# A change to a kernel

A Trainium2 kernel in raw Bass for eight cores. Each change is traced through the code before it is run; then its result is given, and at the end why.

## The inputs

From the reference program:

~~~python
kernel_name = 'mk_prb_d1_jaxref_2048_4272fd'
def setup_inputs(seed: int = 0):
    np.random.seed(seed)
    _w = jnp.asarray
    def _L0_attn_setup():
        import jax, jax.numpy as jnp
        import numpy as np
        HIDDEN = 2048
        HEADS = 16
        HEAD_DIM = HIDDEN // HEADS
        key = jax.random.key(seed)
        ks = jax.random.split(key, 9)
        B, S = (2, 2048)
        x = jax.random.normal(ks[0], (B, S, HIDDEN), dtype=jnp.float32)
        scale = 1.0 / np.sqrt(HIDDEN)
        Wq = jax.random.normal(ks[1], (HIDDEN, HIDDEN), dtype=jnp.float32) * scale
        Wk = jax.random.normal(ks[2], (HIDDEN, HIDDEN), dtype=jnp.float32) * scale
        Wv = jax.random.normal(ks[3], (HIDDEN, HIDDEN), dtype=jnp.float32) * scale
        Wo = jax.random.normal(ks[4], (HIDDEN, HIDDEN), dtype=jnp.float32) * scale
        bq = jnp.zeros((HIDDEN,), dtype=jnp.float32)
        bk = jnp.zeros((HIDDEN,), dtype=jnp.float32)
        bv = jnp.zeros((HIDDEN,), dtype=jnp.float32)
        bo = jnp.zeros((HIDDEN,), dtype=jnp.float32)
        return {'x': x, 'Wq': Wq, 'bq': bq, 'Wk': Wk, 'bk': bk, 'Wv': Wv, 'bv': bv, 'Wo': Wo, 'bo': bo}
    _L0_attn_in = _L0_attn_setup()
    def _L0_ffn_setup():
        import jax, jax.numpy as jnp
        import numpy as np
        TOP_K = 2
        EPS = 1e-06
        key = jax.random.key(seed)
        ks = jax.random.split(key, 5)
        B, S, D, E = (4, 2048, 2048, 8)
        sd = 1.0 / np.sqrt(D)
        return {'x': jax.random.normal(ks[0], (B, S, D), jnp.float32), 'router_w': jax.random.normal(ks[1], (D, E), jnp.float32) * sd, 'router_b': jnp.zeros((E,), jnp.float32), 'expert_w': jax.random.normal(ks[2], (E, D, D), jnp.float32) * sd, 'expert_b': jnp.zeros((E, D), jnp.float32), 'proj_w': jax.random.normal(ks[3], (D, D), jnp.float32) * sd, 'proj_b': jnp.zeros((D,), jnp.float32), 'norm_w': jnp.ones((D,), jnp.float32)}
    _L0_ffn_in = _L0_ffn_setup()
    _d = {
        "L0_attn_x": _L0_attn_in["x"],
        "L0_attn_Wq": _L0_attn_in["Wq"],
        "L0_attn_bq": _L0_attn_in["bq"],
        "L0_attn_Wk": _L0_attn_in["Wk"],
        "L0_attn_bk": _L0_attn_in["bk"],
        "L0_attn_Wv": _L0_attn_in["Wv"],
        "L0_attn_bv": _L0_attn_in["bv"],
        "L0_attn_Wo": _L0_attn_in["Wo"],
        "L0_attn_bo": _L0_attn_in["bo"],
        "L0_ffn_router_w": _L0_ffn_in["router_w"],
        "L0_ffn_router_b": _L0_ffn_in["router_b"],
        "L0_ffn_expert_w": _L0_ffn_in["expert_w"],
        "L0_ffn_expert_b": _L0_ffn_in["expert_b"],
        "L0_ffn_proj_w": _L0_ffn_in["proj_w"],
        "L0_ffn_proj_b": _L0_ffn_in["proj_b"],
        "L0_ffn_norm_w": _L0_ffn_in["norm_w"],
    }
    _x0 = _d["L0_attn_x"]
    _d["L0_attn_x"] = jax.random.normal(jax.random.fold_in(jax.random.key(seed), 1), (8, 2048, 2048), dtype=_x0.dtype)
    del _x0
    return _d
~~~

## The kernel

This version passes the check below. Parts that the changes do not touch are left out, as marked.

~~~python
import numpy as np
import ml_dtypes
from contextlib import ExitStack
import concourse.bass as bass
import concourse.mybir as mybir
from concourse.bass_utils import run_bass_kernel_spmd
F32 = mybir.dt.float32
BF16 = mybir.dt.bfloat16
I32 = mybir.dt.int32
AF = mybir.ActivationFunctionType
ALU = mybir.AluOpType
AX = mybir.AxisListType
PE = mybir.EngineType.PE
NEG = -1e30
S, D, NH, E, HD = 2048, 2048, 16, 8, 128
NT = S // 128
ND = D // 128
NC4 = D // 512
QSCALE = 1.0 / float(np.sqrt(HD))
EPS_LN, EPS_RMS = 1e-5, 1e-6
NS = (2 * S + E * 127) // 128
NV = NC4 * NT
NG = NV + 2 * NH * NC4
def qk_group(n):
    m = n - NV
    chunk, r = divmod(m, 16)
    return NC4 + chunk, r // 4, r % 4, chunk % 2
def by_vector(n):
    return n >= NV and n % 2 == 0
def evicted(n):
    return sum(1 for m in range(n + 1) if by_vector(m) == by_vector(n))
EVICTED = [evicted(n) for n in range(NG)]
XG_AFTER = {NV + 1 + 3 * s: s for s in range(NS)}
NSTEP = NH * NT
PHASES = NC4
PSTEPS = NSTEP // PHASES
MOE_MM = ND + 1
def step_weight(i):
    return 0.5 + 0.325 * (i + 1)
# ... lines 40 to 59 left out
MOE = moe_schedule()
NM = PHASES * NS
FIN = [[m for m, j in MOE[g] if j == MOE_MM - 1] for g in range(NSTEP + 3)]
BEG_STEP = {m: g for g in range(NSTEP) for m, j in MOE[g] if j == 0}
FIN_STEP = {m: g for g in range(NSTEP) for m in FIN[g]}
for _m in range(2, NM):
    assert BEG_STEP[_m] > FIN_STEP[_m - 2]
def banks(g):
    i = g % NT
    if i >= 8:
        return list(range((i + 4) // 4))
    b = 2 * (i % 2)
    return list(range(b, b + (i + 4) // 4))
BANK_FREE = []
_last = {}
for _g in range(NSTEP):
    BANK_FREE.append(max([_last.get(b, 0) for b in banks(_g)]))
    for b in banks(_g):
        _last[b] = _g + 1
def tgroups(g):
    return 1 if g % NT < 8 else 2
TBASE = [sum(tgroups(x) for x in range(g)) for g in range(NSTEP + 1)]
def second_groups(g):
    return sum(1 for x in range(g) if tgroups(x) == 2)
def build_program():
    nc = bass.Bass("TRN2", target_bir_lowering=False)
    def ext(name, shape, dt=F32):
        return nc.dram_tensor(name, shape, dt, kind="ExternalInput").ap()
    def internal(name, shape, dt):
        return nc.dram_tensor(name, shape, dt, kind="Internal").ap()
    dx = ext("x", [S, D])
# ... lines 91 to 96 left out
    dbo, dpb, dnw = ext("bo", [1, D]), ext("pb", [1, D]), ext("nw", [1, D])
# ... lines 98 to 103 left out
    dout = nc.dram_tensor("out", [S, D], F32, kind="ExternalOutput").ap()
    dxn = internal("xn_rows", [S, D], BF16)
# ... lines 106 to 112 left out
    dcat = internal("cat", [NH, 128, S], BF16)
    dz = internal("z", [S, D], F32)
    es = ExitStack()
    def sb(name, shape, dt, where=es, **kw):
        return where.enter_context(nc.sbuf_tensor(name, shape, dt, **kw))
    def ps(name, shape, dt, where):
        return where.enter_context(nc.psum_tensor(name, shape, dt))
# ... lines 120 to 126 left out
    epsr = sb("epsr", [128, 1], F32)
# ... lines 128 to 136 left out
    rrec = sb("rrec", [128, 2], F32)
    ssq = sb("ssq", [128, 2], F32)
    lnv = sb("lnv", [128, 2], F32)
    rstd = sb("rstd", [128, 2], F32)
    es_x = ExitStack()
    xnT = sb("xnT", [128, ND * S], BF16, es_x, side="right")
    xt = [sb(f"xt{i}", [128, D], F32, es_x, side="right") for i in range(2)]
    xn = [sb(f"xn{i}", [128, D], BF16, es_x, side="right") for i in range(2)]
# ... lines 145 to 152 left out
    def rt(name, n, dt=F32):
        return sb("r_" + name, [128, n], dt, es_x, side="right")
# ... lines 155 to 168 left out
    psG = [ps(f"psG{i}", [128, 512], F32, es_p) for i in range(5)]
    es_p.close()
    es_s.close()
    es_x.close()
    es_w = ExitStack()
    W = [sb(f"W{j}", [128, E * 512], BF16, es_w, side="right") for j in range(ND)]
    es_a = ExitStack()
    qt = [sb(f"qt{i}", [128, S], BF16, es_a) for i in range(2)]
    kt = [sb(f"kt{i}", [128, S], BF16, es_a) for i in range(2)]
    vt = [sb(f"vt{i}", [128, S], BF16, es_a) for i in range(2)]
    xgt = [sb(f"xgt{i}", [128, D], BF16, es_a) for i in range(3)]
    pr = [sb(f"pr{i}", [128, S], BF16, es_a) for i in range(2)]
    pt = [sb(f"pt{i}", [128, ND * 256], BF16, es_a) for i in range(2)]
    th = [sb(f"th{i}", [128, 512], F32, es_a) for i in range(2)]
    ys = [sb(f"ys{i}", [128, 512], BF16, es_a) for i in range(3)]
    ot = [sb(f"ot{i}", [128, 256], BF16, es_a) for i in range(2)]
    ebs = [sb(f"ebs{i}", [128, 512], BF16, es_a) for i in range(2)]
    es_q = ExitStack()
    psS = ps("psS", [128, 2048], F32, es_q)
    psP = ps("psP", [128, 1024], BF16, es_q)
    psO = ps("psO", [128, 512], F32, es_q)
    psM = [ps(f"psM{i}", [128, 512], F32, es_q) for i in range(2)]
    es_q.close()
    es_a.close()
    es_e = ExitStack()
    y1 = [sb(f"y1{i}", [128, D], BF16, es_e) for i in range(2)]
    y2 = [sb(f"y2{i}", [128, D], BF16, es_e) for i in range(2)]
    tmp = sb("tmp", [128, D], F32, es_e)
    comb = sb("comb", [128, D], BF16, es_e)
    cT = [sb(f"cT{i}", [128, D], BF16, es_e) for i in range(2)]
    yb = [sb(f"yb{i}", [128, D], F32, es_e) for i in range(2)]
    junk = sb("junk", [128, D], BF16, es_e)
    nwb = sb("nwb", [128, D], BF16, es_e)
    pbb = sb("pbb", [128, D], BF16, es_e)
    es_e.close()
    es_f = ExitStack()
    cat = [sb(f"cat{i}", [128, NH * 256], BF16, es_f) for i in range(2)]
    xf = [sb(f"xf{i}", [128, D], F32, es_f) for i in range(2)]
    zf = [sb(f"zf{i}", [128, D], F32, es_f) for i in range(2)]
    bob = sb("bob", [128, D], BF16, es_f)
    es_f.close()
    es_r = ExitStack()
    psC = [ps(f"psC{i}", [128, 1024], BF16, es_r) for i in range(2)]
    psE = [ps(f"psE{i}", [128, 512], F32, es_r) for i in range(6)]
    es_r.close()
    def sem(name):
        return es.enter_context(nc.semaphore(name))
# ... lines 216 to 220 left out
    d_po = [sem(f"d_po{c}") for c in range(2)]
    d_W = [sem(f"d_W{j}") for j in range(ND)]
    d_q = [sem(f"d_q{i}") for i in range(2)]
    d_k = [sem(f"d_k{i}") for i in range(2)]
    d_v = [sem(f"d_v{i}") for i in range(2)]
    d_xgt = [sem(f"d_xgt{i}") for i in range(3)]
    d_eb = [sem(f"d_eb{i}") for i in range(2)]
    d_y1 = [sem(f"d_y1{i}") for i in range(2)]
    d_y2 = [sem(f"d_y2{i}") for i in range(2)]
    d_yb = [sem(f"d_yb{i}") for i in range(2)]
    d_nw, d_pb, d_bo = sem("d_nw"), sem("d_pb"), sem("d_bo")
    d_cat = [sem(f"d_cat{i}") for i in range(2)]
    d_xf = [sem(f"d_xf{i}") for i in range(2)]
    d_zf = [sem(f"d_zf{i}") for i in range(2)]
    s_xn = [sem(f"s_xn{i}") for i in range(2)]
    s_tok = sem("s_tok")
    s_g = [sem(f"s_g{i}") for i in range(4)]
    s_xg = [sem(f"s_xg{i}") for i in range(2)]
    s_y = [sem(f"s_y{i}") for i in range(3)]
    s_ot = [sem(f"s_ot{i}") for i in range(2)]
    s_z = [sem(f"s_z{i}") for i in range(2)]
    s_out = [sem(f"s_out{i}") for i in range(2)]
    p_xT, p_rt, p_g = sem("p_xT"), sem("p_rt"), sem("p_g")
    p_rank, p_xg = sem("p_rank"), sem("p_xg")
    p_s, p_t, p_pv, p_moe, p_w = sem("p_s"), sem("p_t"), sem("p_pv"), sem("p_moe"), sem("p_w")
    p_c, p_prj, p_o = sem("p_c"), sem("p_prj"), sem("p_o")
    v_ms, v_bn, v_bmu, v_xT, v_dd = sem("v_ms"), sem("v_bn"), sem("v_bmu"), sem("v_xT"), sem("v_dd")
    v_sel, v_slot, v_eo, v_g, v_xg = sem("v_sel"), sem("v_slot"), sem("v_eo"), sem("v_g"), sem("v_xg")
    v_max, v_sc, v_pt, v_y = sem("v_max"), sem("v_sc"), sem("v_pt"), sem("v_y")
    v_comb, v_c, v_prj, v_z, v_out = sem("v_comb"), sem("v_c"), sem("v_prj"), sem("v_z"), sem("v_out")
    a_rs, a_xn, a_xT, a_ex, a_g, a_xg = (sem("a_rs"), sem("a_xn"), sem("a_xT"), sem("a_ex"), sem("a_g"),
                                         sem("a_xg"))
    a_exp, a_th, a_pt, a_o = sem("a_exp"), sem("a_th"), sem("a_pt"), sem("a_o")
    a_tmp, a_c, a_ssq, a_rstd = sem("a_tmp"), sem("a_c"), sem("a_ssq"), sem("a_rstd")
    g_eb, g_y0, g_zx = sem("g_eb"), sem("g_y0"), sem("g_zx")
    def g_sem(n):
        return v_g if by_vector(n) else a_g
    def xnT8(jg, t):
        return xnT.ap().rearrange("p (j t) -> p j t", j=ND)[:, jg * 8:(jg + 1) * 8, t * 128:(t + 1) * 128]
    def three(ap, n):
        return ap.rearrange("p (a b) -> p a b", b=n)
    def pw_rows(j, c):
        return W[j // 2][:, (j % 2) * D + c * 512:(j % 2) * D + (c + 1) * 512]
    def wo_rows(j, c):
        return W[8 + j // 2][:, (j % 2) * D + c * 512:(j % 2) * D + (c + 1) * 512]
    def sync_program(q):
        q.dma_start(out=xt[0][:], in_=dx[0:128, :]).then_inc(d_x[0], 16)
        q.dma_start(out=cb[:], in_=dcb).then_inc(d_c, 16)
        q.dma_start(out=xt[1][:], in_=dx[128:256, :]).then_inc(d_x[1], 16)
        q.dma_start(out=cf[:], in_=dcf).then_inc(d_c, 16)
        q.dma_start(out=cols[:], in_=dcols).then_inc(d_c, 16)
        q.dma_start(out=tokc[:], in_=dtokc).then_inc(d_c, 16)
        q.dma_start(out=s_rb[:], in_=drb.partition_broadcast(128)).then_inc(d_c, 16)
        q.wait_ge(v_ms, 3)
        q.dma_start(out=dtok.rearrange("(p s) o -> p (s o)", p=128), in_=zero[:, 0:NS]).then_inc(d_tz, 16)
        def group_store(n):
            q.wait_ge(g_sem(n), EVICTED[n])
            if n < NV:
                c, t = divmod(n, NT)
                to = dv[t * 128:(t + 1) * 128, c * 512:(c + 1) * 512]
            else:
                chunk, hl, nk, key = qk_group(n)
                h = (chunk - NC4) // 2 * 4 + hl
                to = dqk[key * NH + h, :, nk * 512:(nk + 1) * 512]
            q.dma_start(out=to, in_=gst[n % 4][:]).then_inc(s_g[n % 4], 16)
        for t in range(NT):
            q.wait_ge(a_xn, t + 1)
            if t + 2 < NT:
                q.dma_start(out=xt[t % 2][:], in_=dx[(t + 2) * 128:(t + 3) * 128, :]).then_inc(d_x[t % 2], 16)
            q.dma_start(out=dxn[t * 128:(t + 1) * 128, :], in_=xn[t % 2][:]).then_inc(s_xn[t % 2], 16)
            if t >= 2:
                group_store(t - 2)
        group_store(NT - 2)
        for n in range(NT - 1, NG):
# ... lines 295 to 304 left out
            if n == NV + 80:
# ... lines 306 to 309 left out
                for j in range(8, ND):
                    q.dma_start(out=W[j][:], in_=dwb[j]).then_inc(d_W[j], 16)
        for r in range(4):
            q.wait_ge(s_g[r], 16 * NG // 4)
        for r in range(2):
            q.wait_ge(s_xg[r], 16 * ((NS + 1 - r) // 2))
        def head_load(h):
            b = h % 2
            q.dma_start(out=qt[b][:], in_=dqk[h]).then_inc(d_q[b], 16)
            q.dma_start(out=kt[b][:], in_=dqk[NH + h]).then_inc(d_k[b], 16)
            q.dma_start(out=three(vt[b].ap(), 128),
                        in_=dv[:, h * 128:(h + 1) * 128].rearrange("(t p) d -> p t d", p=128)
                        ).then_inc(d_v[b], 16)
        def xg_load(m):
            q.dma_start(out=xgt[m % 3][:], in_=dxg[m % NS]).then_inc(d_xgt[m % 3], 16)
        head_load(0)
        for j in range(8):
            q.dma_start(out=W[j][:], in_=dwb[j]).then_inc(d_W[j], 16)
        head_load(1)
        for m in range(3):
            xg_load(m)
        for g in range(NSTEP + 3):
            ph, st = divmod(g, PSTEPS)
            if g >= 1:
                for m in FIN[g - 1]:
                    q.wait_ge(v_y, m + 1)
                    s, c = m % NS, m // NS
                    q.dma_start(out=dy[s * 128:(s + 1) * 128, c * 512:(c + 1) * 512], in_=ys[m % 3][:]
                                ).then_inc(s_y[m % 3], 16)
            if g >= 3 and (g - 3) % 2 == 1:
                k = (g - 3) // 2
                h, a = divmod(k, 8)
                q.wait_ge(a_o, k + 1)
                q.dma_start(out=dcat[h, :, a * 256:(a + 1) * 256], in_=ot[k % 2][:]).then_inc(s_ot[k % 2], 16)
            if st == 0 and 0 < ph < PHASES:
                q.wait_ge(d_pc[ph], 16 * ND)
                for j in range(ND):
                    q.wait_ge(p_w, ph * ND - ND + j + 1)
                    q.dma_start(out=W[j][:], in_=dwb[ph * ND + j]).then_inc(d_W[j], 16)
            for m in FIN[g]:
                if m + 3 < NM:
                    q.wait_ge(p_moe, m + 1)
                    xg_load(m + 3)
            if g % NT == 4 and 1 <= g // NT < NH - 1:
                h = g // NT + 1
                q.wait_ge(p_s, (h - 1) * NT)
                q.wait_ge(p_pv, (h - 1) * 8)
                head_load(h)
            if g == FIN_STEP[NM - 1]:
                q.wait_ge(d_po[0], 16 * 8)
                q.wait_ge(d_po[1], 16 * 8)
                for j in range(ND):
                    q.wait_ge(p_w, PHASES * ND - ND + j + 1)
                    q.dma_start(out=W[j][:], in_=dpo[j]).then_inc(d_W[j], 16)
        for t in range(NT):
            q.wait_ge(v_z, t + 1)
            q.dma_start(out=dz[t * 128:(t + 1) * 128, :], in_=yb[t % 2][:]).then_inc(s_z[t % 2], 16)
            if t == NT - 2:
                q.wait_ge(p_c, 2 * NT)
                q.wait_ge(s_ot[0], 16 * NH * 4)
                q.wait_ge(s_ot[1], 16 * NH * 4)
                for b in range(2):
                    q.dma_start(out=three(cat[b].ap(), 256),
                                in_=dcat[:, :, b * 256:(b + 1) * 256].rearrange("h d t -> d h t")
                                ).then_inc(d_cat[b], 16)
        q.wait_ge(s_z[0], 16 * NT // 2)
        q.wait_ge(s_z[1], 16 * NT // 2)
        for t in range(NT):
            if t >= 2:
                q.wait_ge(s_out[t % 2], 16 * (t // 2))
            q.dma_start(out=xf[t % 2][:], in_=dx[t * 128:(t + 1) * 128, :]).then_inc(d_xf[t % 2], 16)
            q.dma_start(out=zf[t % 2][:], in_=dz[t * 128:(t + 1) * 128, :]).then_inc(d_zf[t % 2], 16)
            if t % 2 == 0 and 1 <= t // 2 < 7:
                b = t // 2 + 1
                q.wait_ge(p_o, 8 * NC4 // 4 * 0 + (t // 2) * 2 * NC4)
                q.dma_start(out=three(cat[b % 2].ap(), 256),
                            in_=dcat[:, :, b * 256:(b + 1) * 256].rearrange("h d t -> d h t")
                            ).then_inc(d_cat[b % 2], 16)
            if t >= 1:
                q.wait_ge(v_out, t * NC4)
                q.dma_start(out=dout[(t - 1) * 128:t * 128, :], in_=zf[(t - 1) % 2][:]
                            ).then_inc(s_out[(t - 1) % 2], 16)
        q.wait_ge(v_out, NT * NC4)
        q.dma_start(out=dout[(NT - 1) * 128:, :], in_=zf[(NT - 1) % 2][:]).then_inc(s_out[(NT - 1) % 2], 16)
        q.wait_ge(s_out[0], 16 * NT // 2)
        q.wait_ge(s_out[1], 16 * NT // 2)
    def pool_program(q):
        pieces = iter([(dwb[k], dew[k], d_pc[k // ND]) for k in range(NC4 * ND)]
                      + [(dpo[k], dpw[k], d_po[0]) for k in range(8)]
                      + [(dpo[8 + k], dwo[k], d_po[1]) for k in range(8)])
        def precast(n):
            for _ in range(n):
                to, of, done = next(pieces, (None, None, None))
                if to is not None:
                    q.dma_start(out=to, in_=of).then_inc(done, 16)
        def weights(n):
            if n >= 3:
                q.wait_ge(p_g, 16 * (n - 2))
            of = dwv[n] if n < NC4 else dwqk[n - NC4]
            q.dma_start(out=wr[n % 3][:], in_=of).then_inc(d_wr[n % 3], 16)
        def gather(s):
            if s >= 2:
                q.wait_ge(p_xg, 2 * (s - 1))
            q.indirect_dma_start(out=xgr[s % 2][:], out_offset=None, in_=dxn[:, :],
                                 in_offset=bass.IndirectOffsetOnAxis(ap=idx[:, s:s + 1], axis=0)
                                 ).then_inc(d_xgr[s % 2], 16)
# ... lines 416 to 421 left out
        q.wait_ge(a_xn, NT)
        precast(3)
        q.wait_ge(d_c, 16 * 5)
        q.wait_ge(d_tz, 16)
        q.wait_ge(v_slot, 1)
        for t in range(NT):
            for sl in (sl1, sl2):
                q.indirect_dma_start(out=dtok, out_offset=bass.IndirectOffsetOnAxis(ap=sl[:, t:t + 1], axis=0),
                                     in_=tokc[:, t:t + 1], in_offset=None).then_inc(s_tok, 16)
        precast(5)
        weights(3)
        precast(5)
        weights(4)
        precast(3)
        weights(5)
        q.wait_ge(s_xn[0], 16 * NT // 2)
        q.wait_ge(s_xn[1], 16 * NT // 2)
        q.wait_ge(d_idx, 16)
        for k in range(8):
            for s in range(5 * k, min(5 * k + 5, NS)):
                gather(s)
                precast(1)
            if 6 + k < 12:
                weights(6 + k)
        precast(80)
        for r in range(4):
            q.wait_ge(s_g[r], 16 * NG // 4)
        for r in range(2):
            q.wait_ge(s_xg[r], 16 * ((NS + 1 - r) // 2))
        for b in range(2):
            q.memset(ebs[b][:], 0.0)
        q.drain()
        for c in range(NC4):
            if c >= 2:
                q.wait_ge(p_moe, (c - 1) * NS)
            q.dma_start(out=ebs[c % 2][0:E, :], in_=deb[:, c * 512:(c + 1) * 512]).then_inc(d_eb[c % 2], 16)
        for r in range(3):
            q.wait_ge(s_y[r], 16 * ((NM + 2 - r) // 3))
        q.wait_ge(s_ot[0], 16 * NH * 4)
        q.wait_ge(s_ot[1], 16 * NH * 4)
        def rows(t):
            for y, d_y, sl in ((y1, d_y1, sl1), (y2, d_y2, sl2)):
                q.indirect_dma_start(out=y[t % 2][:], out_offset=None, in_=dy[:, :],
                                     in_offset=bass.IndirectOffsetOnAxis(ap=sl[:, t:t + 1], axis=0)
                                     ).then_inc(d_y[t % 2], 16)
        def residual(t):
            q.dma_start(out=yb[t % 2][:], in_=dxn[t * 128:(t + 1) * 128, :]).then_inc(d_yb[t % 2], 16)
        rows(0)
        residual(0)
        rows(1)
        q.dma_start(out=pbb[:], in_=dpb.partition_broadcast(128)).then_inc(d_pb, 16)
        q.dma_start(out=nwb[:], in_=dnw.partition_broadcast(128)).then_inc(d_nw, 16)
        residual(1)
        q.wait_ge(d_pb, 16)
        for t in range(NT):
            q.wait_ge(d_yb[t % 2], 16 * (t // 2 + 1))
            q.tensor_tensor(yb[t % 2][:], yb[t % 2][:], pbb[:], ALU.add).then_inc(g_y0, 1)
            if t + 2 < NT:
                q.wait_ge(v_comb, t + 1)
                rows(t + 2)
            if 1 <= t < NT - 1:
                q.wait_ge(s_z[(t - 1) % 2], 16 * ((t - 1) // 2 + 1))
                residual(t + 1)
        q.wait_ge(s_z[0], 16 * NT // 2)
        q.wait_ge(s_z[1], 16 * NT // 2)
        q.wait_ge(a_rstd, NT)
        q.dma_start(out=bob[:], in_=dbo.partition_broadcast(128)).then_inc(d_bo, 16)
        q.wait_ge(d_bo, 16)
        for t in range(NT):
            q.wait_ge(d_xf[t % 2], 16 * (t // 2 + 1))
            q.wait_ge(d_zf[t % 2], 16 * (t // 2 + 1))
            q.tensor_tensor(zf[t % 2][:], zf[t % 2][:], bob[:], ALU.add)
            q.drain()
            q.tensor_tensor(zf[t % 2][:], zf[t % 2][:], xf[t % 2][:], ALU.add).then_inc(g_zx, 1)
    def pe_program(q):
        q.wait_ge(d_c, 16 * 5)
        def transpose8(to, of, jg):
            for u in range(8):
                j = jg * 8 + u
                mm = q.transpose(to[:, u * 128:(u + 1) * 128], of[:, j * 128:(j + 1) * 128], ident)
            return mm
        def xn_transposes(t):
            q.wait_ge(a_xn, t + 1)
            for jg in range(2):
                if t:
                    q.wait_ge(v_xT if jg == 0 else a_xT, t)
                transpose8(psT[jg], xn[t % 2], jg).then_inc(p_xT, 1)
        def begin_group(n):
            if n >= 5:
                q.wait_ge(g_sem(n - 5), EVICTED[n - 5])
        def v_group(n):
            c, t = divmod(n, NT)
            begin_group(n)
            for j in range(ND):
                mm = q.matmul(psG[n % 5][:, :], xnT[:, j * S + t * 128:j * S + (t + 1) * 128],
                              wr[c % 3][:, j * 512:(j + 1) * 512], start=j == 0, stop=j == ND - 1)
            mm.then_inc(p_g, 1)
# ... lines 519 to 563 left out
        def load_expert(m):
            place[m] = nc.values_load(eoff[0:1, m % NS:m % NS + 1], engines=[PE], min_val=0,
                                      max_val=(E - 1) * 512,
                                      skip_runtime_bounds_check_because="seven is the largest expert kept")
        def moe(units):
            for m, j in units:
# ... lines 570 to 579 left out
                if s == 0 and j < ND:
                    q.wait_ge(d_W[j], 16 * (ph + 1))
                if j == ND:
                    if s == 0:
# ... lines 584 to 626 left out
        def values(k):
# ... lines 628 to 632 left out
            if k:
                q.wait_ge(a_o, k)
            if a == 0:
                q.wait_ge(d_v[h % 2], 16 * (h // 2 + 1))
# ... lines 637 to 642 left out
        for g in range(NSTEP + 2):
# ... lines 644 to 656 left out
            else:
                moe(u[n // 3:])
        q.wait_ge(a_o, NSTEP // 2)
        q.wait_ge(v_y, NM)
        def comb_transposes(t):
            q.wait_ge(v_comb, t + 1)
            for jg in range(2):
                if t:
                    q.wait_ge(v_c if jg == 0 else a_c, t)
                transpose8(psC[jg], comb, jg).then_inc(p_c, 1)
        comb_transposes(0)
        for j in range(8):
            q.wait_ge(d_W[j], 16 * (PHASES + 1))
        for t in range(NT):
            if t + 1 < NT:
                comb_transposes(t + 1)
            q.wait_ge(v_c, t + 1)
            q.wait_ge(a_c, t + 1)
            for c in range(NC4):
                n = t * NC4 + c
                if n >= 6:
                    q.wait_ge(v_prj, n - 5)
                for j in range(ND):
                    mm = q.matmul(psE[n % 6][:, :], cT[t % 2][:, j * 128:(j + 1) * 128], pw_rows(j, c),
                                  start=j == 0, stop=j == ND - 1)
                mm.then_inc(p_prj, 1)
        for j in range(8, ND):
            q.wait_ge(d_W[j], 16 * (PHASES + 1))
        for t in range(NT):
            if t % 2 == 0:
                q.wait_ge(d_cat[t // 2 % 2], 16 * (t // 4 + 1))
            for c in range(NC4):
                n = NT * NC4 + t * NC4 + c
                if n - 6 < NT * NC4:
                    q.wait_ge(v_prj, n - 5)
                else:
                    q.wait_ge(v_out, n - 5 - NT * NC4)
                for j in range(ND):
                    mm = q.matmul(psE[n % 6][:, :],
                                  cat[t // 2 % 2][:, j * 256 + (t % 2) * 128:j * 256 + (t % 2 + 1) * 128],
                                  wo_rows(j, c), start=j == 0, stop=j == ND - 1)
                mm.then_inc(p_o, 1)
    def vector_program(q):
        q.memset(epsc[:], EPS_LN).then_inc(v_ms, 1)
        q.memset(epsr[:], EPS_RMS).then_inc(v_ms, 1)
        q.memset(zero[:], 0).then_inc(v_ms, 1)
        q.wait_ge(d_c, 16 * 5)
        q.tensor_scalar_mul(bqs[:], cols[:, 0:NH], QSCALE)
        def xT_out(t):
            q.wait_ge(p_xT, 2 * t + 1)
            q.tensor_copy(xnT8(0, t), three(psT[0].ap(), 128)).then_inc(v_xT, 1)
        for t in range(NT):
            b = t % 2
# ... lines 710 to 720 left out
        xT_out(NT - 1)
        def wide(ap):
            return ap.unsqueeze(2).to_broadcast([128, NT, E])
        def across(ap):
            return ap.unsqueeze(1).to_broadcast([128, NT, E])
        def pick(of, mx, oh):
            q.tensor_reduce(mx[:], three(of[:], E), AX.X, ALU.max)
            q.drain()
            q.tensor_tensor(three(eq[:], E), three(of[:], E), wide(mx[:]), ALU.is_equal)
            q.drain()
            q.tensor_tensor(three(cc[:], E), three(eq[:], E), across(c_w8), ALU.mult)
            q.drain()
            q.tensor_reduce(rr[:], three(cc[:], E), AX.X, ALU.max)
            q.drain()
            q.tensor_tensor(three(oh[:], E), three(cc[:], E), wide(rr[:]), ALU.is_equal)
            q.drain()
# ... lines 737 to 742 left out
        pick(l2, mx2, oh2)
        q.tensor_tensor(msel[:], oh1[:], oh2[:], ALU.add).then_inc(v_sel, 1)
        q.tensor_tensor(dd[:], mx2[:], mx1[:], ALU.subtract).then_inc(v_dd, 1)
        q.memset(acc[:, 0:E], 0.0)
# ... lines 747 to 812 left out
        for g in range(NSTEP + 2):
# ... lines 814 to 826 left out
            if 1 <= g <= NSTEP:
# ... lines 828 to 832 left out
                q.tensor_copy(three(pt[k % 2].ap(), 256)[:, 0:n, r * 128:(r + 1) * 128],
                              three(psP[:, 0:n * 128], 128)).then_inc(v_pt, 1)
            if g < NSTEP:
                b = g % 2
# ... lines 837 to 841 left out
        def combine(t):
            q.wait_ge(a_tmp, t + 1)
            q.wait_ge(d_y2[t % 2], 16 * (t // 2 + 1))
            if t:
                q.wait_ge(p_c, 2 * t)
            q.scalar_tensor_tensor(comb[:], y2[t % 2][:], wt2[:, t:t + 1], tmp[:], ALU.mult, ALU.add
                                   ).then_inc(v_comb, 1)
            q.wait_ge(p_c, 2 * t + 1)
            if t >= 2:
                q.wait_ge(p_prj, (t - 1) * NC4)
            q.tensor_copy(cT[t % 2][:, 0:1024], psC[0][:]).then_inc(v_c, 1)
        combine(0)
        q.wait_ge(d_nw, 16)
        for t in range(NT):
            if t + 1 < NT:
                combine(t + 1)
            q.wait_ge(g_y0, t + 1)
            for c in range(NC4):
                n = t * NC4 + c
                q.wait_ge(p_prj, n + 1)
                q.tensor_tensor(yb[t % 2][:, c * 512:(c + 1) * 512], yb[t % 2][:, c * 512:(c + 1) * 512],
                                psE[n % 6][:, :], ALU.add).then_inc(v_prj, 1)
            q.wait_ge(a_rstd, t + 1)
            q.drain()
            q.scalar_tensor_tensor(yb[t % 2][:], yb[t % 2][:], rstd[:, t % 2:t % 2 + 1], nwb[:], ALU.mult, ALU.mult
                                   ).then_inc(v_z, 1)
        for t in range(NT):
            q.wait_ge(g_zx, t + 1)
            for c in range(NC4):
                n = NT * NC4 + t * NC4 + c
                q.wait_ge(p_o, t * NC4 + c + 1)
                q.tensor_tensor(zf[t % 2][:, c * 512:(c + 1) * 512], zf[t % 2][:, c * 512:(c + 1) * 512],
                                psE[n % 6][:, :], ALU.add).then_inc(v_out, 1)
    def scalar_program(q):
        def xT_out(t):
            q.wait_ge(p_xT, 2 * t + 2)
            q.copy(xnT8(1, t), three(psT[1].ap(), 128)).then_inc(a_xT, 1)
        def v_out(n):
            q.wait_ge(p_g, n + 1)
            if n >= 4:
                q.wait_ge(s_g[n % 4], 16 * (n // 4))
            q.copy(gst[n % 4][:], psG[n % 5][:, :]).then_inc(a_g, 1)
        q.wait_ge(v_ms, 2)
        for t in range(NT):
# ... lines 886 to 888 left out
            q.drain()
            q.activation(rsig[:, b:b + 1], lnv[:, b:b + 1], AF.Exp, scale=-0.5).then_inc(a_rs, 1)
            if t:
                xT_out(t - 1)
# ... lines 893 to 903 left out
        q.wait_ge(v_dd, 1)
        q.activation(ex[:], dd[:], AF.Exp).then_inc(a_ex, 1)
        for n in range(NT, NG):
            if n < NV:
                v_out(n)
            elif not by_vector(n):
# ... lines 910 to 912 left out
                q.wait_ge(s_g[n % 4], 16 * (n // 4))
                bias = cols[:, NH + h:NH + h + 1] if key else bqs[:, h:h + 1]
                q.activation(gst[n % 4][:], psG[n % 5][:, :], AF.Identity, bias=bias,
                             scale=1.0 if key else QSCALE).then_inc(a_g, 1)
            if n in XG_AFTER:
                s = XG_AFTER[n]
                q.wait_ge(p_xg, 2 * s + 2)
                if s >= 2:
                    q.wait_ge(s_xg[s % 2], 16 * (s // 2))
                q.copy(xgst[s % 2][:, 1024:2048], psT[1][:]).then_inc(a_xg, 1)
        for g in range(NSTEP + 2):
            i = g % NT
            if g:
                for m in FIN[g - 1]:
                    q.wait_ge(p_moe, m + 1)
                    if m >= 2:
                        q.wait_ge(v_y, m - 1)
                    q.activation(th[m % 2][:], psM[m % 2][:, :], AF.Tanh, scale=0.5).then_inc(a_th, 1)
            if g < NSTEP:
                b = g % 2
                o = banks(g)[0] * 512
                q.wait_ge(v_max, g + 1)
                if g >= 2:
                    q.wait_ge(p_t, TBASE[g - 1])
                q.activation(pr[b][:, 0:(i + 1) * 128], psS[:, o:o + (i + 1) * 128], AF.Exp, bias=nmax[:, b:b + 1],
                             accum_out=rsum[:, b:b + 1]).then_inc(a_exp, 1)
            if 1 <= g <= NSTEP and tgroups(g - 1) == 2:
                k, r = divmod(g - 1, 2)
                n = (g - 1) % NT + 1 - 8
                q.wait_ge(p_t, TBASE[g - 1] + 2)
                if k >= 2 and r == 0:
                    q.wait_ge(p_pv, k - 1)
                q.copy(three(pt[k % 2].ap(), 256)[:, 8:8 + n, r * 128:(r + 1) * 128],
                       three(psP[:, 0:n * 128], 128)).then_inc(a_pt, 1)
            if g >= 2 and (g - 2) % 2 == 1:
                k = (g - 2) // 2
                h = k // 8
                q.wait_ge(p_pv, k + 1)
                if k >= 2:
                    q.wait_ge(s_ot[k % 2], 16 * (k // 2))
                q.activation(ot[k % 2][:], psO[:, 0:256], AF.Identity, bias=cols[:, 2 * NH + h:2 * NH + h + 1]
                             ).then_inc(a_o, 1)
        def scaled(t):
            q.wait_ge(d_y1[t % 2], 16 * (t // 2 + 1))
            if t:
                q.wait_ge(v_comb, t)
            q.activation(tmp[:], y1[t % 2][:], AF.Copy, scale=wt1[:, t:t + 1]).then_inc(a_tmp, 1)
            q.wait_ge(p_c, 2 * t + 2)
            if t >= 2:
                q.wait_ge(p_prj, (t - 1) * NC4)
            q.copy(cT[t % 2][:, 1024:2048], psC[1][:]).then_inc(a_c, 1)
        scaled(0)
        for t in range(NT):
            b = t % 2
            if t + 1 < NT:
                scaled(t + 1)
            q.wait_ge(v_prj, (t + 1) * NC4)
            q.drain()
            q.activation(junk[:], yb[b][:], AF.Square, accum_out=ssq[:, b:b + 1])
            q.drain()
            q.activation(lnv[:, b:b + 1], ssq[:, b:b + 1], AF.Ln, scale=1.0 / D, bias=epsr[:])
            q.drain()
            q.activation(rstd[:, b:b + 1], lnv[:, b:b + 1], AF.Exp, scale=-0.5).then_inc(a_rstd, 1)
    with nc.Block() as block:
        block.tensor(pe_program)
        block.vector(vector_program)
        block.scalar(scalar_program)
        block.sync(sync_program)
        block.gpsimd(pool_program)
    es_w.close()
    es.close()
    return nc
def _consts():
# ... lines 986 to 998 left out
def _chunks(w):
    return np.ascontiguousarray(w.reshape(ND, 128, NC4, 512).transpose(2, 1, 0, 3)).reshape(NC4, 128, ND * 512)
def make_weights(W):
    cb, cf, tok = _consts()
    q, k = _chunks(W["Wq"].T), _chunks(W["Wk"].T)
    ew = W["ew"].reshape(E, ND, 128, NC4, 512).transpose(3, 1, 2, 0, 4)
    def rows(w):
        return np.ascontiguousarray(w.reshape(8, 2, 128, D).transpose(0, 2, 1, 3)).reshape(8, 128, 2 * D)
    return {
# ... lines 1008 to 1020 left out
def kernel(L0_attn_x, L0_attn_Wq, L0_attn_bq, L0_attn_Wk, L0_attn_bk,
# ... lines 1022 to 1025 left out
    W = dict(
# ... lines 1027 to 1051 left out
~~~

## The check

Each version is built for the chip and then run in the instruction-level simulator with its race detector on. The run must end, and the outputs must be finite and agree with the reference within bounds. A version can fail by a data race, a semaphore race, a deadlock, NaN or inf, wrong values, a read of memory that it has not written, or a refusal by the build. The simulator fills memory that was never written with NaN and refuses most reads of bytes that still belong to an earlier tile.

## Change 1, to the kernel above

~~~diff
--- before.py
+++ after.py
@@ -138,6 +138,7 @@
     ssq = sb("ssq", [128, 2], F32)
     lnv = sb("lnv", [128, 2], F32)
     rstd = sb("rstd", [128, 2], F32)
+    bob = sb("bob", [128, D], BF16)
     es_x = ExitStack()
     xnT = sb("xnT", [128, ND * S], BF16, es_x, side="right")
     xt = [sb(f"xt{i}", [128, D], F32, es_x, side="right") for i in range(2)]
@@ -177,12 +178,12 @@
     kt = [sb(f"kt{i}", [128, S], BF16, es_a) for i in range(2)]
     vt = [sb(f"vt{i}", [128, S], BF16, es_a) for i in range(2)]
     xgt = [sb(f"xgt{i}", [128, D], BF16, es_a) for i in range(3)]
+    th = [sb(f"th{i}", [128, 512], F32, es_a) for i in range(2)]
+    ys = [sb(f"ys{i}", [128, 512], BF16, es_a) for i in range(3)]
+    ebs = [sb(f"ebs{i}", [128, 512], BF16, es_a) for i in range(2)]
+    ot = [sb(f"ot{i}", [128, 256], BF16, es_a) for i in range(2)]
     pr = [sb(f"pr{i}", [128, S], BF16, es_a) for i in range(2)]
     pt = [sb(f"pt{i}", [128, ND * 256], BF16, es_a) for i in range(2)]
-    th = [sb(f"th{i}", [128, 512], F32, es_a) for i in range(2)]
-    ys = [sb(f"ys{i}", [128, 512], BF16, es_a) for i in range(3)]
-    ot = [sb(f"ot{i}", [128, 256], BF16, es_a) for i in range(2)]
-    ebs = [sb(f"ebs{i}", [128, 512], BF16, es_a) for i in range(2)]
     es_q = ExitStack()
     psS = ps("psS", [128, 2048], F32, es_q)
     psP = ps("psP", [128, 1024], BF16, es_q)
@@ -190,23 +191,26 @@
     psM = [ps(f"psM{i}", [128, 512], F32, es_q) for i in range(2)]
     es_q.close()
     es_a.close()
+    es_b = ExitStack()
+    yb = [sb(f"yb{i}", [128, D], F32, es_b) for i in range(3)]
     es_e = ExitStack()
     y1 = [sb(f"y1{i}", [128, D], BF16, es_e) for i in range(2)]
     y2 = [sb(f"y2{i}", [128, D], BF16, es_e) for i in range(2)]
     tmp = sb("tmp", [128, D], F32, es_e)
     comb = sb("comb", [128, D], BF16, es_e)
     cT = [sb(f"cT{i}", [128, D], BF16, es_e) for i in range(2)]
-    yb = [sb(f"yb{i}", [128, D], F32, es_e) for i in range(2)]
     junk = sb("junk", [128, D], BF16, es_e)
     nwb = sb("nwb", [128, D], BF16, es_e)
     pbb = sb("pbb", [128, D], BF16, es_e)
     es_e.close()
     es_f = ExitStack()
     cat = [sb(f"cat{i}", [128, NH * 256], BF16, es_f) for i in range(2)]
-    xf = [sb(f"xf{i}", [128, D], F32, es_f) for i in range(2)]
-    zf = [sb(f"zf{i}", [128, D], F32, es_f) for i in range(2)]
-    bob = sb("bob", [128, D], BF16, es_f)
+    xf, zf = [], []
+    for i in range(2):
+        xf.append(sb(f"xf{i}", [128, D], F32, es_f))
+        zf.append(sb(f"zf{i}", [128, D], F32, es_f))
     es_f.close()
+    es_b.close()
     es_r = ExitStack()
     psC = [ps(f"psC{i}", [128, 1024], BF16, es_r) for i in range(2)]
     psE = [ps(f"psE{i}", [128, 512], F32, es_r) for i in range(6)]
@@ -227,7 +231,7 @@
     d_eb = [sem(f"d_eb{i}") for i in range(2)]
     d_y1 = [sem(f"d_y1{i}") for i in range(2)]
     d_y2 = [sem(f"d_y2{i}") for i in range(2)]
-    d_yb = [sem(f"d_yb{i}") for i in range(2)]
+    d_yb = [sem(f"d_yb{i}") for i in range(3)]
     d_nw, d_pb, d_bo = sem("d_nw"), sem("d_pb"), sem("d_bo")
     d_cat = [sem(f"d_cat{i}") for i in range(2)]
     d_xf = [sem(f"d_xf{i}") for i in range(2)]
@@ -238,7 +242,7 @@
     s_xg = [sem(f"s_xg{i}") for i in range(2)]
     s_y = [sem(f"s_y{i}") for i in range(3)]
     s_ot = [sem(f"s_ot{i}") for i in range(2)]
-    s_z = [sem(f"s_z{i}") for i in range(2)]
+    s_z = [sem(f"s_z{i}") for i in range(3)]
     s_out = [sem(f"s_out{i}") for i in range(2)]
     p_xT, p_rt, p_g = sem("p_xT"), sem("p_rt"), sem("p_g")
     p_rank, p_xg = sem("p_rank"), sem("p_xg")
@@ -336,11 +340,6 @@
                     s, c = m % NS, m // NS
                     q.dma_start(out=dy[s * 128:(s + 1) * 128, c * 512:(c + 1) * 512], in_=ys[m % 3][:]
                                 ).then_inc(s_y[m % 3], 16)
-            if g >= 3 and (g - 3) % 2 == 1:
-                k = (g - 3) // 2
-                h, a = divmod(k, 8)
-                q.wait_ge(a_o, k + 1)
-                q.dma_start(out=dcat[h, :, a * 256:(a + 1) * 256], in_=ot[k % 2][:]).then_inc(s_ot[k % 2], 16)
             if st == 0 and 0 < ph < PHASES:
                 q.wait_ge(d_pc[ph], 16 * ND)
                 for j in range(ND):
@@ -361,36 +360,46 @@
                 for j in range(ND):
                     q.wait_ge(p_w, PHASES * ND - ND + j + 1)
                     q.dma_start(out=W[j][:], in_=dpo[j]).then_inc(d_W[j], 16)
-        for t in range(NT):
+        def cat_load(b):
+            q.dma_start(out=three(cat[b % 2].ap(), 256),
+                        in_=dcat[:, :, b * 256:(b + 1) * 256].rearrange("h d t -> d h t")
+                        ).then_inc(d_cat[b % 2], 16)
+        def x_load(t):
+            q.dma_start(out=xf[t % 2][:], in_=dx[t * 128:(t + 1) * 128, :]).then_inc(d_xf[t % 2], 16)
+        def z_load(t):
+            q.dma_start(out=zf[t % 2][:], in_=dz[t * 128:(t + 1) * 128, :]).then_inc(d_zf[t % 2], 16)
+        def z_store(t):
             q.wait_ge(v_z, t + 1)
-            q.dma_start(out=dz[t * 128:(t + 1) * 128, :], in_=yb[t % 2][:]).then_inc(s_z[t % 2], 16)
-            if t == NT - 2:
-                q.wait_ge(p_c, 2 * NT)
-                q.wait_ge(s_ot[0], 16 * NH * 4)
-                q.wait_ge(s_ot[1], 16 * NH * 4)
-                for b in range(2):
-                    q.dma_start(out=three(cat[b].ap(), 256),
-                                in_=dcat[:, :, b * 256:(b + 1) * 256].rearrange("h d t -> d h t")
-                                ).then_inc(d_cat[b], 16)
-        q.wait_ge(s_z[0], 16 * NT // 2)
-        q.wait_ge(s_z[1], 16 * NT // 2)
-        for t in range(NT):
-            if t >= 2:
-                q.wait_ge(s_out[t % 2], 16 * (t // 2))
-            q.dma_start(out=xf[t % 2][:], in_=dx[t * 128:(t + 1) * 128, :]).then_inc(d_xf[t % 2], 16)
-            q.dma_start(out=zf[t % 2][:], in_=dz[t * 128:(t + 1) * 128, :]).then_inc(d_zf[t % 2], 16)
-            if t % 2 == 0 and 1 <= t // 2 < 7:
-                b = t // 2 + 1
-                q.wait_ge(p_o, 8 * NC4 // 4 * 0 + (t // 2) * 2 * NC4)
-                q.dma_start(out=three(cat[b % 2].ap(), 256),
-                            in_=dcat[:, :, b * 256:(b + 1) * 256].rearrange("h d t -> d h t")
-                            ).then_inc(d_cat[b % 2], 16)
-            if t >= 1:
-                q.wait_ge(v_out, t * NC4)
-                q.dma_start(out=dout[(t - 1) * 128:t * 128, :], in_=zf[(t - 1) % 2][:]
-                            ).then_inc(s_out[(t - 1) % 2], 16)
-        q.wait_ge(v_out, NT * NC4)
-        q.dma_start(out=dout[(NT - 1) * 128:, :], in_=zf[(NT - 1) % 2][:]).then_inc(s_out[(NT - 1) % 2], 16)
+            q.dma_start(out=dz[t * 128:(t + 1) * 128, :], in_=yb[t % 3][:]).then_inc(s_z[t % 3], 16)
+        for t in range(NT - 2):
+            z_store(t)
+        q.wait_ge(v_comb, NT)
+        q.wait_ge(s_ot[0], 16 * NH * 4)
+        q.wait_ge(s_ot[1], 16 * NH * 4)
+        cat_load(0)
+        cat_load(1)
+        x_load(0)
+        q.wait_ge(p_c, 2 * NT)
+        q.wait_ge(p_prj, (NT - 1) * NC4)
+        q.wait_ge(s_z[0], 16)
+        z_load(0)
+        z_store(NT - 2)
+        z_store(NT - 1)
+        for r in range(3):
+            q.wait_ge(s_z[r], 16 * ((NT + 2 - r) // 3))
+        x_load(1)
+        z_load(1)
+        for t in range(1, NT + 1):
+            q.wait_ge(v_out, t * NC4)
+            q.dma_start(out=dout[(t - 1) * 128:t * 128, :], in_=zf[(t - 1) % 2][:]
+                        ).then_inc(s_out[(t - 1) % 2], 16)
+            if t + 1 < NT:
+                x_load(t + 1)
+                q.wait_ge(s_out[(t - 1) % 2], 16 * ((t + 1) // 2))
+                z_load(t + 1)
+            if t % 2 == 0 and t // 2 + 1 < 8:
+                q.wait_ge(p_o, t * NC4)
+                cat_load(t // 2 + 1)
         q.wait_ge(s_out[0], 16 * NT // 2)
         q.wait_ge(s_out[1], 16 * NT // 2)
     def pool_program(q):
@@ -430,20 +439,19 @@
                                      in_=tokc[:, t:t + 1], in_offset=None).then_inc(s_tok, 16)
         precast(5)
         weights(3)
-        precast(5)
+        precast(4)
         weights(4)
-        precast(3)
+        precast(4)
         weights(5)
+        q.dma_start(out=bob[:], in_=dbo.partition_broadcast(128)).then_inc(d_bo, 16)
         q.wait_ge(s_xn[0], 16 * NT // 2)
         q.wait_ge(s_xn[1], 16 * NT // 2)
         q.wait_ge(d_idx, 16)
         for k in range(8):
             for s in range(5 * k, min(5 * k + 5, NS)):
                 gather(s)
-                precast(1)
             if 6 + k < 12:
                 weights(6 + k)
-        precast(80)
         for r in range(4):
             q.wait_ge(s_g[r], 16 * NG // 4)
         for r in range(2):
@@ -455,42 +463,45 @@
             if c >= 2:
                 q.wait_ge(p_moe, (c - 1) * NS)
             q.dma_start(out=ebs[c % 2][0:E, :], in_=deb[:, c * 512:(c + 1) * 512]).then_inc(d_eb[c % 2], 16)
+            for j in range(ND):
+                q.wait_ge(d_W[j], 16 * (c + 1))
+            precast(ND)
         for r in range(3):
             q.wait_ge(s_y[r], 16 * ((NM + 2 - r) // 3))
-        q.wait_ge(s_ot[0], 16 * NH * 4)
-        q.wait_ge(s_ot[1], 16 * NH * 4)
         def rows(t):
             for y, d_y, sl in ((y1, d_y1, sl1), (y2, d_y2, sl2)):
                 q.indirect_dma_start(out=y[t % 2][:], out_offset=None, in_=dy[:, :],
                                      in_offset=bass.IndirectOffsetOnAxis(ap=sl[:, t:t + 1], axis=0)
                                      ).then_inc(d_y[t % 2], 16)
         def residual(t):
-            q.dma_start(out=yb[t % 2][:], in_=dxn[t * 128:(t + 1) * 128, :]).then_inc(d_yb[t % 2], 16)
+            q.dma_start(out=yb[t % 3][:], in_=dxn[t * 128:(t + 1) * 128, :]).then_inc(d_yb[t % 3], 16)
+        def with_bias(t):
+            q.wait_ge(d_yb[t % 3], 16 * (t // 3 + 1))
+            q.tensor_tensor(yb[t % 3][:], yb[t % 3][:], pbb[:], ALU.add).then_inc(g_y0, 1)
         rows(0)
+        rows(1)
+        q.wait_ge(a_o, NSTEP // 2)
         residual(0)
-        rows(1)
         q.dma_start(out=pbb[:], in_=dpb.partition_broadcast(128)).then_inc(d_pb, 16)
         q.dma_start(out=nwb[:], in_=dnw.partition_broadcast(128)).then_inc(d_nw, 16)
         residual(1)
+        residual(2)
         q.wait_ge(d_pb, 16)
-        for t in range(NT):
-            q.wait_ge(d_yb[t % 2], 16 * (t // 2 + 1))
-            q.tensor_tensor(yb[t % 2][:], yb[t % 2][:], pbb[:], ALU.add).then_inc(g_y0, 1)
+        with_bias(0)
+        for t in range(NT):
+            if t + 1 < NT:
+                with_bias(t + 1)
             if t + 2 < NT:
                 q.wait_ge(v_comb, t + 1)
                 rows(t + 2)
-            if 1 <= t < NT - 1:
-                q.wait_ge(s_z[(t - 1) % 2], 16 * ((t - 1) // 2 + 1))
-                residual(t + 1)
-        q.wait_ge(s_z[0], 16 * NT // 2)
-        q.wait_ge(s_z[1], 16 * NT // 2)
-        q.wait_ge(a_rstd, NT)
-        q.dma_start(out=bob[:], in_=dbo.partition_broadcast(128)).then_inc(d_bo, 16)
+            if t >= 1 and t + 2 < NT:
+                q.wait_ge(s_z[(t - 1) % 3], 16 * ((t - 1) // 3 + 1))
+                residual(t + 2)
         q.wait_ge(d_bo, 16)
         for t in range(NT):
-            q.wait_ge(d_xf[t % 2], 16 * (t // 2 + 1))
             q.wait_ge(d_zf[t % 2], 16 * (t // 2 + 1))
             q.tensor_tensor(zf[t % 2][:], zf[t % 2][:], bob[:], ALU.add)
+            q.wait_ge(d_xf[t % 2], 16 * (t // 2 + 1))
             q.drain()
             q.tensor_tensor(zf[t % 2][:], zf[t % 2][:], xf[t % 2][:], ALU.add).then_inc(g_zx, 1)
     def pe_program(q):
@@ -668,12 +679,12 @@
         for j in range(8):
             q.wait_ge(d_W[j], 16 * (PHASES + 1))
         for t in range(NT):
-            if t + 1 < NT:
-                comb_transposes(t + 1)
             q.wait_ge(v_c, t + 1)
             q.wait_ge(a_c, t + 1)
             for c in range(NC4):
                 n = t * NC4 + c
+                if c == 2 and t + 1 < NT:
+                    comb_transposes(t + 1)
                 if n >= 6:
                     q.wait_ge(v_prj, n - 5)
                 for j in range(ND):
@@ -846,25 +857,37 @@
                 q.wait_ge(p_c, 2 * t)
             q.scalar_tensor_tensor(comb[:], y2[t % 2][:], wt2[:, t:t + 1], tmp[:], ALU.mult, ALU.add
                                    ).then_inc(v_comb, 1)
+        def cT_out(t):
             q.wait_ge(p_c, 2 * t + 1)
             if t >= 2:
                 q.wait_ge(p_prj, (t - 1) * NC4)
             q.tensor_copy(cT[t % 2][:, 0:1024], psC[0][:]).then_inc(v_c, 1)
+        def projected(t, c):
+            n = t * NC4 + c
+            q.wait_ge(p_prj, n + 1)
+            q.tensor_tensor(yb[t % 3][:, c * 512:(c + 1) * 512], yb[t % 3][:, c * 512:(c + 1) * 512],
+                            psE[n % 6][:, :], ALU.add).then_inc(v_prj, 1)
+        def normed(t):
+            q.wait_ge(a_rstd, t + 1)
+            q.drain()
+            q.scalar_tensor_tensor(yb[t % 3][:], yb[t % 3][:], rstd[:, t % 2:t % 2 + 1], nwb[:], ALU.mult, ALU.mult
+                                   ).then_inc(v_z, 1)
         combine(0)
+        cT_out(0)
         q.wait_ge(d_nw, 16)
         for t in range(NT):
             if t + 1 < NT:
                 combine(t + 1)
             q.wait_ge(g_y0, t + 1)
-            for c in range(NC4):
-                n = t * NC4 + c
-                q.wait_ge(p_prj, n + 1)
-                q.tensor_tensor(yb[t % 2][:, c * 512:(c + 1) * 512], yb[t % 2][:, c * 512:(c + 1) * 512],
-                                psE[n % 6][:, :], ALU.add).then_inc(v_prj, 1)
-            q.wait_ge(a_rstd, t + 1)
-            q.drain()
-            q.scalar_tensor_tensor(yb[t % 2][:], yb[t % 2][:], rstd[:, t % 2:t % 2 + 1], nwb[:], ALU.mult, ALU.mult
-                                   ).then_inc(v_z, 1)
+            projected(t, 0)
+            if t:
+                normed(t - 1)
+            projected(t, 1)
+            if t + 1 < NT:
+                cT_out(t + 1)
+            projected(t, 2)
+            projected(t, 3)
+        normed(NT - 1)
         for t in range(NT):
             q.wait_ge(g_zx, t + 1)
             for c in range(NC4):
@@ -920,7 +943,7 @@
                 if s >= 2:
                     q.wait_ge(s_xg[s % 2], 16 * (s // 2))
                 q.copy(xgst[s % 2][:, 1024:2048], psT[1][:]).then_inc(a_xg, 1)
-        for g in range(NSTEP + 2):
+        for g in range(NSTEP + 3):
             i = g % NT
             if g:
                 for m in FIN[g - 1]:
@@ -944,7 +967,12 @@
                     q.wait_ge(p_pv, k - 1)
                 q.copy(three(pt[k % 2].ap(), 256)[:, 8:8 + n, r * 128:(r + 1) * 128],
                        three(psP[:, 0:n * 128], 128)).then_inc(a_pt, 1)
-            if g >= 2 and (g - 2) % 2 == 1:
+            if g >= 3 and (g - 3) % 2 == 1:
+                k = (g - 3) // 2
+                h, a = divmod(k, 8)
+                q.wait_ge(a_o, k + 1)
+                q.dma_start(out=dcat[h, :, a * 256:(a + 1) * 256], in_=ot[k % 2][:]).then_inc(s_ot[k % 2], 16)
+            if 2 <= g < NSTEP + 2 and (g - 2) % 2 == 1:
                 k = (g - 2) // 2
                 h = k // 8
                 q.wait_ge(p_pv, k + 1)
@@ -957,22 +985,28 @@
             if t:
                 q.wait_ge(v_comb, t)
             q.activation(tmp[:], y1[t % 2][:], AF.Copy, scale=wt1[:, t:t + 1]).then_inc(a_tmp, 1)
+        def cT_out(t):
             q.wait_ge(p_c, 2 * t + 2)
             if t >= 2:
                 q.wait_ge(p_prj, (t - 1) * NC4)
             q.copy(cT[t % 2][:, 1024:2048], psC[1][:]).then_inc(a_c, 1)
         scaled(0)
-        for t in range(NT):
-            b = t % 2
+        cT_out(0)
+        scaled(1)
+        for t in range(NT + 1):
+            if t:
+                b = (t - 1) % 2
+                q.wait_ge(v_prj, t * NC4)
+                q.drain()
+                q.activation(junk[:], yb[(t - 1) % 3][:], AF.Square, accum_out=ssq[:, b:b + 1])
+                q.drain()
+                q.activation(lnv[:, b:b + 1], ssq[:, b:b + 1], AF.Ln, scale=1.0 / D, bias=epsr[:])
+                q.drain()
+                q.activation(rstd[:, b:b + 1], lnv[:, b:b + 1], AF.Exp, scale=-0.5).then_inc(a_rstd, 1)
+            if t + 2 < NT:
+                scaled(t + 2)
             if t + 1 < NT:
-                scaled(t + 1)
-            q.wait_ge(v_prj, (t + 1) * NC4)
-            q.drain()
-            q.activation(junk[:], yb[b][:], AF.Square, accum_out=ssq[:, b:b + 1])
-            q.drain()
-            q.activation(lnv[:, b:b + 1], ssq[:, b:b + 1], AF.Ln, scale=1.0 / D, bias=epsr[:])
-            q.drain()
-            q.activation(rstd[:, b:b + 1], lnv[:, b:b + 1], AF.Exp, scale=-0.5).then_inc(a_rstd, 1)
+                cT_out(t + 1)
     with nc.Block() as block:
         block.tensor(pe_program)
         block.vector(vector_program)
~~~

### Trace

1. The hunks in order.
 - `bob` [128, D] BF16 moves from `es_f` to `es`, so it lives for the whole kernel.
 - In `es_a`, `th`, `ys`, `ebs`, `ot` now precede `pr`, `pt`.
 - `yb` gets three buffers in a new stack `es_b`, which stays open under both `es_e` and `es_f`. `xf` and `zf` interleave.
 - `d_yb` and `s_z` get three semaphores each.
 - Sync: the `dcat` store leaves for the scalar queue. The tail becomes `z_store`, `cat_load`, `x_load`, `z_load`.
 - Pool: `precast` counts change, `bob` is loaded early, and precasting of later phases moves into the `ebs` loop. The `s_ot` waits are replaced by `a_o`, `with_bias` runs one tile ahead, and `residual` runs at t+2.
 - PE: `comb_transposes(t+1)` moves to c == 2.
 - Vector: `combine` is split, and `normed(t-1)` comes after `projected(t,0)`.
 - Scalar: `dcat` store, loop to NSTEP+3, and the tail skewed by one tile.

2. Left-side bytes per partition, counted from the `es` top. `es_a`: qt 0-8192, kt to 16384, vt to 24576, xgt to 36864, th to 40960, ys to 44032, ebs to 46080, ot to 47104, pr to 55296, pt to 71680. Projection stage: yb 0-24576, y1 to 32768, y2 to 40960, tmp to 49152, comb to 53248, cT to 61440, junk to 65536, nwb to 69632, pbb to 73728. Final stage: yb 0-24576, cat to 40960, xf0 to 49152, zf0 to 57344, xf1 to 65536, zf1 to 73728. W takes 16 x 8192 = 131072 on the right. Previously `es_e` was 65536 and `es_a` 71680, so the peak grows by 2048, plus 4096 for `bob`. With about 208 KiB less 131072, about 81,800 remain; 73728 leaves about 8,000 for `es`, `bob` included. The `es` total contains left-out constants: cb, cf, cols and others. The sum cannot be formed; `ident` and router constants are among them.

3. Does the earlier stage also have room for `bob`? xnT is 65536, xt 16384, xn 8192, with the rest left out. `xgt`-type staging and `wr` (3 x 16384) cannot be placed, so this too stays open.

4. Precasting. Pieces: 64 for dwb, then 16 for dpo. Printed precasts before the gathers were 3+5+5+3 = 16 and now 3+5+4+4 = 16, if the left-out pool lines 416 to 421 contain none. Then `precast(ND)` at c = 0..3 gives 64, a total of 80. Phase 0's W loads need `d_pc[0]`; its sixteen pieces are issued up front. Phase 1's are issued at c = 0 after `d_W[j] >= 16`.

5. Is there a cycle? `d_W` at value 16(c+1) is raised by Sync's load for phase c. For c = 1 that load waits `d_pc[1]`, issued by Pool at c = 0, which precedes. At c = 2 Pool waits `p_moe >= NS` and `d_W >= 48`; Sync's phase-2 load needs `d_pc[2]`, issued at c = 1 after phase 1's load. At c = 3 the final 16 go out before `d_po` is needed. `ebs` for c = 1 is issued after phase 0's W has loaded; c = 2 after phase 1's W has loaded and before phase 2 loads, but phase 2's `d_W` wait follows the ebs DMA. No cycle.

6. Does the `d_W` wait clash with later increments? `d_W >= 16` could be met only by the first load, since the second waits `d_pc[1]`, which Pool issues after this wait. For c = 3, `d_W >= 64`; the dpo load waits `d_po`, issued after. Ordered.

7. `dcat` store on Scalar: at g it waits `a_o >= k+1`, with k = (g-3)/2, raised by Scalar's own activation at g-1. The last, k = 127, is at g = 258, inside NSTEP+3 = 259. `FIN[g-1]` at g = 258 reads FIN[257], and FIN has NSTEP+3 entries. `ot` reuse still waits `s_ot[k%2] >= 16*(k//2)`. The activation for k at g = 2k+3 comes after the store of k-1 at 2k+2. Sound. The bounded condition stops an extra k = 128 at g = 259, which never occurs anyway.

8. Pool start of the tail. `rows(0)` writes y1[0], y2[0] at 24576-40960, over xgt and th. The `s_y` waits show every ys store ended, hence `v_y`, hence th read and xgt consumed by PE. rows(0) and rows(1) cover y1 and y2 in full, 24576 to 40960, stopping exactly at ys. No attention buffer that is still live lies there: vt ends at 24576. `residual(0)` writes yb0 at 0-8192 over qt, after `a_o >= 128`, meaning all PV ended and scores before it. yb1 covers kt, yb2 covers vt. Good.

9. `tmp` 40960-49152 covers ys, ebs, ot and the start of pr. Who orders the `ot` stores against the write of `tmp`? Scalar's `scaled(0)` waits `d_y1[0]`, then writes `tmp` over `ot` at 46080-47104. The `ot` stores of k = 126 and 127 are DMAs issued by Scalar itself, reading `ot`. Formerly Pool waited `s_ot` before `rows(0)`, which put the wait behind `d_y1`. Now that wait is gone; `rows(0)` waits only `s_y`. Issue on the queue does not wait for the DMA.

10. Is any other wait in between? Scalar's final loop trip g = 258 waits `a_o >= 128`, issues the store of k = 127, then `scaled(0)` waits `d_y1[0] >= 16`, raised by a Pool gather gated by `s_y` only. At g = 257 `k >= 2` waits `s_ot[1] >= 16*63`, covering k = 125. Stores 126 and 127 stay unwaited until Sync's `s_ot` waits before `cat_load`, and Sync's waits order only the cat loads. The Trainium skill's DMA page says the completion semaphore is the ordering an author has. Sizes again: th is 2 x 512 x 4 = 4096; ys 3 x 1024 = 3072; ebs 2 x 1024; ot 2 x 512. So ot is 46080-47104, inside tmp's 40960-49152.

11. Could y1's bytes shift this? The rows order in `es_e` is y1, y2, tmp; 24576 + 16384 = 40960. The overlap holds unless the allocator places otherwise, and both stacks start from the same top. `ebs` in the same region was consumed by PE, covered through `v_y`. The `tmp` write therefore can meet the DMA read of `ot[1]` with nothing ordering them.

12. The remaining tail. `yb` rotation: `residual(t+2)` waits the s_z of t-1, same slot. `z_load(0)` writes zf0 at 49152-57344 over comb and cT0, after `p_c >= 32` and `p_prj >= 60`; tile 15 uses cT1 at 57344. `x_load(0)` writes xf0 at 40960 over tmp, after `v_comb >= 16`; cat covers y1, y2, likewise. xf1 and zf1 cover cT1, junk, nwb, pbb after all `s_z`. PE's transposes at c == 2 feed `cT_out` in Vector after `projected(t,1)`; no cycle. `ssq` and `rstd` parity: `normed(t-1)` on Vector precedes the v_prj that Scalar needs for t+1. These close.

13. Forecast: the `tmp` write against the last `ot` stores is unordered, and a race detector would report it whatever the timing. Space is an unformed sum and ranks behind. The likeliest first failure is a data race.

Verdict before the run: it fails with a data race (chance of passing: 14 in 100).

### Result

The version failed with a data race.

~~~text
RaceCondition: Single-core race (core 0)
WRITE(tmp) without proper synchronization with prior op READ(ot0) that updates s_ot0 to 1024, but this WRITE only waited on s_ot0 >= 1008. The prior op is SDMA packets on HWDGE queue of Activation (qActDynamicHW) engines 0,1,2,3,4,5,6,7,8,9,10,11,12,13,14,15 (#126 on engine 0).
Prior Instruction I-28078 : ACT DMACopy out=[dt.bfloat16@cat_set+3933696:[[2048, 128], [1, 256]]] in=[dt.bfloat16@ot0_set:[[256, 128], [1, 256]]] queue=qActDynamicHW mode=Copy oob_is_err=True cce_op=AluOpType.bypass single_packet=False ant_dge_precooked=True  update:S[s_ot0]+=16
Current Instruction I-28085 : ACT Activation out=[dt.float32@tmp_set:[[2048, 128], [1, 2048]]] in=[dt.bfloat16@y10_set:[[2048, 128], [1, 2048]], 0, dt.float32@wt1_set:[[16, 128], [1, 1]], 0] func=ActivationFunctionType.Copy  update:S[a_tmp]++1
~~~

## Trying a fix

Step 10 found it. The message's 1008 is `16 * (k // 2)` at k = 126; that store itself brings `s_ot0` to 1024, and k = 127 does so on `s_ot[1]`. Scalar must wait for both totals before `scaled(0)`; the `y1` and `y2` gathers need no such wait.

~~~diff
--- before.py
+++ after.py
@@ -991,4 +991,6 @@
                 q.wait_ge(p_prj, (t - 1) * NC4)
             q.copy(cT[t % 2][:, 1024:2048], psC[1][:]).then_inc(a_c, 1)
+        q.wait_ge(s_ot[0], 16 * NH * 4)
+        q.wait_ge(s_ot[1], 16 * NH * 4)
         scaled(0)
         cT_out(0)
~~~

Each `ot` slot has 64 stores, so both counts reach exactly 1024, and Scalar has issued every store before it waits: no deadlock. The `tmp` write then follows the last reads of `ot`, and `xf0` over `tmp` inherits that order through `v_comb`. Later overlays, the `z_load(0)` count and the skewed tail were recounted and hold; the build got past space. What remains is a later fault resting on left-out lines. Chance of passing: 86 in 100.

The patched version passed the check.

The run confirms the order that was missing: with both full counts waited for before `scaled(0)`, the check passes; the patched version was not run on a chip. It cures the fault and adds no order beyond that. The only overlap that it takes away is that of the last `ot` stores with the `tmp` write, which was the race itself. Waiting on Pool before `rows(0)`, as the kernel did before the change, would also order it, but no run tested that here.

## Why change 1 failed

Two things protected these lines before the change. Pool waited for the full `s_ot` counts before `rows(0)`, so `d_y1` carried that order to Scalar's `tmp` write. `ot` also lay at 68608-69632 of the left stack, above the 65536 bytes of the projection stage.

The rule is the Trainium skill's DMA page: only the full completion count shows that a DMA has finished, so a chip could store `tmp` bytes into the last `cat` columns (not run).

The trace in hindsight. The forecast was right. Steps 9 and 10 decided it: the removed `s_ot` waits and stores 126 and 127 left unwaited.

Step 8 is false in "y1[0], y2[0] at 24576-40960, over xgt and th": they take 24576-28672 and 32768-36864, over `xgt` only; `th` lies under `y2[1]`.

Step 10 is false in "Sync's waits order only the cat loads": `x_load(0)` and later Sync work follow them too, though after `v_comb`, so `tmp` gains nothing.

Step 11 names only `ot[1]`; the message names `ot0`, and both overlap.

Step 5's "before phase 2 loads" has no wait behind it.

Steps 2 to 4 rested on left-out lines; the program was built, which settles the space doubt, and the patched version passed with the new `precast` counts.

To carry over. When a change moves buffers that share bytes across stages, or removes a completion wait, list which later buffers cover each DMA source, and check that the last DMAs that read it are waited for at their full count before the write that covers it.
